# A change to a kernel

A Trainium2 kernel in raw Bass. Each change is traced through the code before it is run; then its result is given, and at the end why.

## The inputs

The reference program's inputs, by name, type and shape:

~~~text
x: float32 [2, 48, 48, 384]
L0_conv_in_proj_w: float32 [768, 384]
L0_conv_conv_w: float32 [768, 1, 3, 3]
L0_conv_conv_b: float32 [768]
L0_conv_x_proj_weight: float32 [4, 44, 192]
L0_conv_dt_projs_weight: float32 [4, 192, 12]
L0_conv_dt_projs_bias: float32 [4, 192]
L0_conv_A_logs: float32 [768, 16]
L0_conv_Ds: float32 [768]
L0_conv_out_norm_w: float32 [768]
L0_conv_out_norm_b: float32 [768]
L0_conv_out_proj_w: float32 [384, 768]
L1_conv_W_qkv: float32 [384, 1152]
L1_conv_gp_w: float32 [20, 384]
L1_conv_t_param: float32 [1]
L1_conv_W_proj: float32 [384, 384]
L3_conv_qkv_w: float32 [384, 1152]
L3_conv_qkv_b: float32 [1152]
L3_conv_proj_w: float32 [384, 384]
L3_conv_proj_b: float32 [384]
L3_conv_rel_pos_h: float32 [63, 64]
L3_conv_rel_pos_w: float32 [63, 64]
~~~

## The kernel

This version passes the check below. Parts that the changes do not touch are left out, as marked.

~~~python
import concourse.bass as bass
from concourse import mybir
from contextlib import ExitStack
F32 = mybir.dt.float32
BF16 = mybir.dt.bfloat16
ALU = mybir.AluOpType
ACT = mybir.ActivationFunctionType
AX = mybir.AxisListType
B, H, W, C = 2, 48, 48, 384
L = H * W
T = B * L
CT = C // 128
GN_GROUP = C // 32
# ... lines 14 to 21 left out
NH3, D3 = 6, 64
QT = L // 128
BY, BX = 8, 16
NBX = W // BX
HALF = H // BY // 2
BROW = NBX * 128
REL_W, REL_H = 3 * BX, 3 * HALF * BY
REL = REL_W + REL_H
class Phase:
# ... lines 31 to 35 left out
    def sb(self, name, shape, dt=F32):
        return self.stack.enter_context(self.nc.sbuf_tensor(f"{self.name}_{name}", shape, dt))
    def psum(self, name, shape, dt=F32):
        return self.stack.enter_context(self.nc.psum_tensor(f"{self.name}_{name}", shape, dt))
    def sem(self, name):
        s = self.nc.alloc_semaphore(f"{self.name}_{name}")
        self.sems.append(s)
        return s
# ... lines 44 to 57 left out
        ps = [ph.psum(f"ps{r}", [128, CT, 128]) for r in range(2)]
# ... lines 59 to 96 left out
def to_tokens(nc, xc, out, ident):
    with Phase(nc, "tt") as ph:
# ... lines 99 to 101 left out
        ps = [ph.psum(f"ps{r}", [128, CT, 128]) for r in range(2)]
        s_idn, s_turned, s_copied = (ph.sem(n) for n in ("idn", "turned", "copied"))
        s_chn = [ph.sem(f"chn{r}") for r in range(2)]
        s_out = [ph.sem(f"out{r}") for r in range(2)]
        xc_v = xc.rearrange("(t p) (n w) -> n p t w", p=128, w=128)
        out_v = out.rearrange("(n p) c -> n p c", p=128)
        with nc.Block() as block:
# ... lines 109 to 145 left out
            def _(act):
# ... lines 147 to 150 left out
                for r in range(2):
                    act.wait_ge(s_out[r], 16 * (T // 256))
def rows_first(ap):
    return ap.rearrange("p (b y x) -> p y b x", b=NBX, y=BY)
def group_norm(nc, tag, xc, xn, gmat, blocks=False, eps=1e-5):
    NCH = 6
    NPIECE = L // BROW if blocks else 1
    with Phase(nc, f"gn{tag}") as ph:
# ... lines 159 to 169 left out
        ps = ph.psum("ps", [128, 2, CT, B])
        s_gm, s_mv, s_mean, s_spread, s_var, s_std, s_xn, s_out, s_link = (
# ... lines 172 to 175 left out
        with nc.Block() as block:
            @block.sync
            def _(sp):
# ... lines 179 to 181 left out
                for t in range(CT):
                    sp.wait_ge(s_xn, B * NPIECE * (t + 1))
                    sp.dma_start(xn_v[t], xo[:, t, :, :]).then_inc(s_out, 16)
                sp.wait_ge(s_out, 16 * CT)
            @block.vector
            def _(dve):
# ... lines 188 to 210 left out
                for t in range(CT):
                    for b in range(B):
                        for s, w in spans(L, L // NPIECE):
# ... lines 214 to 216 left out
                            dve.tensor_scalar(dst, src, mean[:, t, b:b + 1], rstd[:, t, b:b + 1],
                                              ALU.subtract, ALU.mult).then_inc(s_xn, 1)
# ... lines 219 to 248 left out
def conv_inputs(nc, xn, w_in, params, ident, u):
    PE_TAPS, V_TAPS = 3, 6
    with Phase(nc, "ci") as ph:
# ... lines 252 to 261 left out
        s_w, s_zero, s_projected, s_placed, s_diag, s_conv, s_taps, s_silu, s_out0, s_out1 = (
            ph.sem(n) for n in "w zero in pad diag conv taps u out0 out1".split())
        s_out = [s_out0, s_out1]
        s_x = [ph.sem(f"x{t}") for t in range(CT)]
        units = [(k, kind) for k in range(K) for kind in range(KINDS)]
        with nc.Block() as block:
            @block.sync
            def _(sp):
# ... lines 270 to 275 left out
                for n, (k, kind) in enumerate(units):
                    sp.wait_ge(s_silu, NC0 * (n + 1))
                    sp.dma_start(u[n], ut[:, n % 2, :]).then_inc(s_out[n % 2], 16)
                for r in range(2):
                    sp.wait_ge(s_out[r], 16 * len(units) // 2)
# ... lines 281 to 357 left out
            def _(act):
                act.wait_ge(s_zero, 1)
                act.wait_ge(s_w, 48)
                def place(n, chunks):
                    for c in chunks:
# ... lines 363 to 367 left out
                        act.activation(pad[:, n % 2, 8 * c + 1:8 * c + 9, 1:W + 1],
                                       pi[m % 2][:, :].rearrange("p (y x) -> p y x", x=W), ACT.Copy).then_inc(s_placed, 1)
                def finish(n, chunks):
                    k, kind = units[n]
                    if n >= 2:
                        act.wait_ge(s_out[n % 2], 16 * (n // 2))
# ... lines 374 to 385 left out
def scan_inputs(nc, u, w_x, w_dt, params, dt_out, du_out, b_out, c_out):
# ... lines 387 to 389 left out
    WC = 512
    parts = spans(L, WC)
    NP = len(parts)
    RING = 3
    units = [(k, t) for k in range(K) for t in range(KINDS)]
    with Phase(nc, "si") as ph:
# ... lines 396 to 402 left out
        rest = ph.sb("rest", [96, 2, WC])
# ... lines 404 to 410 left out
        ps = ph.psum("ps", [128, 8, WC])
# ... lines 412 to 421 left out
        with nc.Block() as block:
            @block.sync
            def _(sp):
# ... lines 425 to 429 left out
                for j, (k, t) in enumerate(units):
                    if t == 0:
                        sp.wait_ge(s_cd, NP * (k + 1))
                        sp.dma_start(c_out[HB * k:HB * (k + 1), :], cd[0:HB, k % 2, :]).then_inc(s_c_out, 16)
                        sp.wait_ge(s_part2, NP * (k + 1))
# ... lines 435 to 440 left out
                    if t == KINDS - 1 and k + 2 < K:
                        sp.wait_ge(s_xdbl, NP * (k + 1))
# ... lines 443 to 452 left out
            def _(pe):
                pe.wait_ge(s_const, 48)
                def x_dbl(k):
                    pe.wait_ge(s_u[k % 2], 16 * (k // 2 + 1))
                    for c, (at, w) in enumerate(parts):
                        m = NP * k + c
                        if m >= RING:
                            pe.wait_ge(s_cd, m - RING + 1)
                            pe.wait_ge(s_part0, m - RING + 1)
                            pe.wait_ge(s_rest, m - RING + 1)
# ... lines 463 to 466 left out
                def dt_rows(k, t):
                    j = KINDS * k + t
                    pe.wait_ge(s_cd, NP * (k + 1))
# ... lines 470 to 481 left out
            def _(act):
                act.wait_ge(s_const, 48)
                act.wait_ge(s_turn, 1)
                def rows(k):
# ... lines 486 to 489 left out
                    for c, (at, w) in enumerate(parts):
                        m = NP * k + c
                        act.wait_ge(s_xdbl, m + 1)
                        act.activation(bp[0][64:64 + HB, at:at + w], bank(c)[64:64 + HB, 0:w], ACT.Copy).then_inc(s_part0, 1)
                        act.activation(cd[0:D0 + ND, k % 2, at:at + w], bank(c)[0:D0 + ND, 0:w], ACT.Copy).then_inc(s_cd, 1)
                        act.wait_ge(s_rest, m + 1)
                        act.activation(bp[1][64:64 + HB, at:at + w], rest[64:64 + HB, c % 2, 0:w],
                                       ACT.Copy).then_inc(s_part1, 1)
# ... lines 498 to 521 left out
            def _(dve):
                def rows(k):
                    for c, (at, w) in enumerate(parts):
# ... lines 525 to 528 left out
                        dve.tensor_tensor(rest[64:64 + HB, c % 2, 0:w], bank(c)[64:64 + HB, 0:w],
                                          bp[0][64:64 + HB, at:at + w], ALU.subtract).then_inc(s_rest, 1)
                        dve.wait_ge(s_part1, m + 1)
                        dve.tensor_tensor(bp[2][64:64 + HB, at:at + w], rest[64:64 + HB, c % 2, 0:w],
                                          bp[1][64:64 + HB, at:at + w], ALU.subtract).then_inc(s_part2, 1)
# ... lines 534 to 558 left out
def selective_scan(nc, u, dt_in, du_in, b_in, c_in, params, sel, ident, y):
    HB = B * NS
    TH = 3
    HL = L // TH
# ... lines 563 to 567 left out
    with Phase(nc, "ss") as ph:
# ... lines 569 to 579 left out
        ps = ph.psum("ps", [128, 8, 512])
# ... lines 581 to 583 left out
        s_pb, s_out = ([ph.sem(f"{n}{r}") for r in range(2)] for n in ("pb", "out"))
# ... lines 585 to 592 left out
        with nc.Block() as block:
            @block.sync
            def _(sp):
# ... lines 596 to 598 left out
                def rows(k):
                    sp.dma_start(pb[:, k % 2, :], b_in[k]).then_inc(s_pb[k % 2], 16)
                def piece(j, h, dst, src):
                    part = slice(HL * h, HL * (h + 1))
                    sp.dma_start(dst[:, j % 2, part], src[j, :, part]).then_inc(s_tile[j % 2][h], 16)
# ... lines 604 to 611 left out
                def store(g):
                    sp.wait_ge(s_y_taken, g + 1)
                    j, h = g // TH, g % TH
                    sp.dma_start(y[j, :, HL * h:HL * (h + 1)], yt[:, g % 2, :]).then_inc(s_out[g % 2], 16)
# ... lines 616 to 640 left out
                for r in range(2):
                    sp.wait_ge(s_out[r], 16 * (len(thirds) // 2))
# ... lines 643 to 704 left out
            def _(act):
# ... lines 706 to 708 left out
                act.activation(a_rate[:, :, :, :], a_exp[:, :, :, :], ACT.Copy, scale=-1.0).then_inc(s_rate, 1)
# ... lines 710 to 715 left out
                def take(g):
                    act.wait_ge(s_gathered, NS * (g + 1) + RING)
                    if g >= 2:
                        act.wait_ge(s_out[g % 2], 16 * (g // 2))
                    act.activation(yt[:, g % 2, :], y_ps, ACT.Copy).then_inc(s_y_taken, 1)
# ... lines 721 to 774 left out
def norm_project(nc, y, norm_w, norm_b, w_out, xc, out, eps=1e-5):
    NT = CI // 128
    with Phase(nc, "np") as ph:
# ... lines 778 to 792 left out
        (s_w, s_ones, s_turned, s_mean, s_centred, s_squared, s_var, s_std, s_rstd, s_scaled, s_affine, s_projected, s_sum, s_out) = (
            ph.sem(n) for n in "w ones turned mean yc sq var std rstd scaled yn o sum out".split())
        s_y_loaded = [ph.sem(f"y{r}") for r in range(2)]
        s_x = [ph.sem(f"x{b}") for b in range(B)]
        N = B * NC0
# ... lines 798 to 802 left out
        with nc.Block() as block:
            @block.sync
            def _(sp):
# ... lines 806 to 816 left out
                for b in range(B):
                    sp.wait_ge(s_sum, CT * NC0 * (b + 1))
                    sp.dma_start(out_v[b], x[:, b, :, :]).then_inc(s_out, 16)
                sp.wait_ge(s_out, 16 * B)
# ... lines 821 to 830 left out
            def _(dve):
# ... lines 832 to 846 left out
                def center(m):
# ... lines 848 to 851 left out
                    for j in range(NT):
                        dve.tensor_tensor(yc[:, m % 3, j, :], yr[:, j, c * CH:(c + 1) * CH], pm[:, :],
                                          ALU.subtract).then_inc(s_centred, 1)
# ... lines 855 to 947 left out
def box_similarity(nc, xc, xn, out, band, norm):
# ... lines 949 to 953 left out
    with Phase(nc, "box") as ph:
# ... lines 955 to 967 left out
        both = ph.sb("both", [128, CW])
# ... lines 969 to 973 left out
        s_band, s_zero, s_padded, s_sum1, s_sum2, s_num, s_pe, s_div, s_link, s_pool = (
            ph.sem(n) for n in "band zero padded sum1 sum2 num pe div link pool".split())
        s_xin = [ph.sem(f"xin{r}") for r in range(2)]
        s_res = [ph.sem(f"res{r}") for r in range(2)]
        s_out = [ph.sem(f"out{r}") for r in range(2)]
# ... lines 979 to 981 left out
        with nc.Block() as block:
            @block.sync
            def _(sp):
# ... lines 985 to 992 left out
                for u, (b, t) in enumerate(units):
                    sp.wait_ge(s_done, NCH * (u + 1))
                    sp.dma_start(out_v[b, t], xres[:, u % 2, :]).then_inc(s_out[u % 2], 16)
                    if u + 2 < len(units):
                        sp.wait_ge(s_out[u % 2], 16 * (u // 2 + 1))
                        sp.dma_start(xres[:, u % 2, :], xc_v[units[u + 2][0], units[u + 2][1]])\
                          .then_inc(s_res[u % 2], 16)
                for r in range(2):
                    sp.wait_ge(s_out[r], 16 * (len(units) // 2))
# ... lines 1002 to 1019 left out
            def _(act):
# ... lines 1021 to 1028 left out
                for u, (b, t) in enumerate(units):
# ... lines 1030 to 1034 left out
                    act.activation(pad[:, u % 2, :, LO:LO + W], x, ACT.Copy).then_inc(s_padded, 1)
# ... lines 1036 to 1099 left out
SWP = 384
# ... lines 1101 to 1108 left out
def project_split(nc, tag, xn, w, scale, bias, parts, plain):
    with Phase(nc, f"ps{tag}") as ph:
# ... lines 1111 to 1116 left out
        rest = ph.sb("rest", [128, 2, SWP])
        ps = [ph.psum(f"ps{r}", [128, SWP]) for r in range(2)]
        s_aff, s_mm, s_y, s_p0, s_rest, s_p1, s_p2 = (
            ph.sem(n) for n in "affine matmul y part0 rest part1 part2".split())
# ... lines 1121 to 1128 left out
        with nc.Block() as block:
            @block.sync
            def _(sp):
# ... lines 1132 to 1137 left out
                def body(j, i, r):
                    if not (isinstance(j, int) and j == 0):
                        sp.wait_ge(s_mm, NB * j)
                        sp.dma_start(wt[:, 1 - r, :, :], w_v[j + 1]).then_inc(s_w[1 - r], 16)
                    for b in range(B):
                        sp.wait_ge(s_p2, NB * j + NCP * (b + 1))
# ... lines 1144 to 1152 left out
            def _(pe):
                for t in range(CT):
                    pe.wait_ge(s_x[t], 16)
                def body(j, i, r):
                    pe.wait_ge(s_w[r], 16 * i + 16)
                    for c in range(NB):
# ... lines 1159 to 1162 left out
                        last.then_inc(s_mm, 1)
                pairs(pe, JOBS, body)
            @block.vector
            def _(dve):
                dve.sem_inc(s_y, 2)
                dve.wait_ge(s_aff, 32)
                def plain_chunk(j, i, r, c):
# ... lines 1170 to 1172 left out
                    dve.wait_ge(s_mm, NB * j + (c + 1))
                    dve.tensor_scalar(y[:, r, b, k * SWP:(k + 1) * SWP], ps[c % 2][:, :], cols(bi[:, :], 1)[:, j, :],
                                      cols(sc[:, :], 1)[:, j, :], ALU.add, ALU.mult).then_inc(s_y, 1)
                def rest_chunk(j, r, c):
                    b, k = c // NCP, c % NCP
                    dve.wait_ge(s_p0, NB * j + (c + 1))
                    if c >= 2 or not (isinstance(j, int) and j == 0):
                        dve.wait_ge(s_p2, NB * j + (c - 1))
                    dve.tensor_tensor(rest[:, c % 2, :], y[:, r, b, k * SWP:(k + 1) * SWP],
                                      p[0][:, r, b, k * SWP:(k + 1) * SWP], ALU.subtract).then_inc(s_rest, 1)
# ... lines 1183 to 1190 left out
            def _(act):
                def body(j, i, r):
                    for c in range(NB):
                        b, k = c // NCP, c % NCP
                        part = slice(k * SWP, (k + 1) * SWP)
                        act.wait_ge(s_y, NB * j + (c + 3))
                        act.activation(p[0][:, r, b, part], y[:, r, b, part], ACT.Copy).then_inc(s_p0, 1)
                        act.wait_ge(s_rest, NB * j + (c + 1))
                        act.activation(p[1][:, r, b, part], rest[:, c % 2, :], ACT.Copy).then_inc(s_p1, 1)
                pairs(act, JOBS, body)
            @block.gpsimd
            def _(pool):
                def body(j, i, r):
                    for c in range(NB):
                        b, k = c // NCP, c % NCP
                        part = slice(k * SWP, (k + 1) * SWP)
                        pool.wait_ge(s_p1, NB * j + (c + 1))
                        pool.tensor_tensor(p[2][:, r, b, part], rest[:, c % 2, :], p[1][:, r, b, part],
                                           ALU.subtract).then_inc(s_p2, 1)
# ... lines 1210 to 1219 left out
def values(nc, tag, xn, w, bias, v, nh, dh):
    with Phase(nc, f"va{tag}") as ph:
# ... lines 1222 to 1226 left out
        ps = [ph.psum(f"ps{r}", [128, C]) for r in range(2)]
        s_w, s_xs, s_mm, s_vs = (ph.sem(n) for n in "w xs matmul vs".split())
        s_x = [ph.sem(f"x{b}") for b in range(B)]
        s_out = [ph.sem(f"out{r}") for r in range(2)]
        x_t = x[:, :, :].rearrange("p t (b n w) -> p t b n w", w=128, b=B)
        v_v = v.rearrange("(b h) p t d -> b t p h d", b=B)
        with nc.Block() as block:
            @block.sync
            def _(sp):
# ... lines 1236 to 1241 left out
                def body(b, i, r):
                    sp.wait_ge(s_vs, QT * b + 2 * i + (r + 3))
                    sp.dma_start(v_v[b, 2 * i + r], vs[:, r, :].rearrange("p (h d) -> p h d", d=dh))\
                      .then_inc(s_out[r], 16)
                tiles(sp, body)
                for r in range(2):
                    sp.wait_ge(s_out[r], 16 * (B * QT // 2))
            @block.gpsimd
            def _(pool):
                def body(b, i, r):
                    pool.wait_ge(s_x[b], 16)
                    pool.wait_ge(s_mm, QT * b + 2 * i + (r + 1))
# ... lines 1254 to 1256 left out
            def _(pe):
                pe.sem_inc(s_mm, 2)
                pe.wait_ge(s_w, 32)
                def body(b, i, r):
# ... lines 1261 to 1265 left out
                    last.then_inc(s_mm, 1)
                tiles(pe, body)
            @block.vector
            def _(dve):
                dve.sem_inc(s_vs, 2)
                dve.wait_ge(s_w, 32)
                def body(b, i, r):
                    dve.wait_ge(s_mm, QT * b + 2 * i + (r + 3))
                    if b or not isinstance(i, int):
                        dve.wait_ge(s_out[r], 16 * (QT // 2 * b + i))
                    dve.tensor_tensor(vs[:, r, :], ps[r][:, :], bi[:, :], ALU.add).then_inc(s_vs, 1)
                tiles(dve, body, peel=True)
def project_out(nc, tag, att, w, bias, xc, out, sums=None, inverse=None):
    with Phase(nc, f"po{tag}") as ph:
# ... lines 1280 to 1283 left out
        ps = [ph.psum(f"ps{r}", [128, SWP]) for r in range(2)]
        s_w, s_mm, s_sum, s_out = (ph.sem(n) for n in "w matmul sum out".split())
# ... lines 1286 to 1288 left out
        if sums is not None:
            nhb = sums.shape[0]
            rows = B * C // nhb
# ... lines 1292 to 1294 left out
            s_zin, s_zrec, s_zout, s_scaled = (ph.sem(n) for n in "zin zrec zout scaled".split())
# ... lines 1296 to 1298 left out
        with nc.Block() as block:
            @block.sync
            def _(sp):
# ... lines 1302 to 1311 left out
                for b in range(B):
                    sp.dma_start(a[:, :, b, :], att_v[b]).then_inc(s_a[b], 16)
                    if sums is not None:
                        for h in range(nhb // B):
                            at = h * rows
                            sp.dma_start(inv[at % 128:at % 128 + rows, at // 128, b, :],
                                         inverse[nhb // B * b + h].partition_broadcast(rows)).then_inc(s_inv[b], 16)
                    sp.dma_start(x[:, :, b, :], xc_v[b]).then_inc(s_x[b], 16)
                for b in range(B):
                    sp.wait_ge(s_sum, NB * (b + 1) + 2)
                    sp.dma_start(out_v[b], x[:, :, b, :]).then_inc(s_out, 16)
                sp.wait_ge(s_out, 16 * B)
# ... lines 1324 to 1329 left out
            def _(pe):
                pe.wait_ge(s_w, 32)
                def body(b, i, m):
# ... lines 1333 to 1342 left out
                    last.then_inc(s_mm, 1)
                chunks(pe, body)
            @block.vector
            def _(dve):
# ... lines 1347 to 1357 left out
                def body(b, i, m):
# ... lines 1359 to 1364 left out
                    if sums is not None:
                        old = xo.rearrange("p (y b x) -> p y b x", b=NBX, y=BY)
                        pieces = [(old[:, :, k], rows_first(new)[:, :, k]) for k in range(NBX)]
                    dve.wait_ge(s_mm, NB * b + 2 * CT * i + (m + 1))
# ... lines 1369 to 1372 left out
def group_weights(nc, q, gpd, t_param, parts, ident):
    HP = NH1 * GP // 2
    TG = 4 * GP
    N = B * QT
    with Phase(nc, "gw") as ph:
        gp = ph.sb("gp", [128, CT, TG])
        idn = ph.sb("idn", [128, 128])
        qs = ph.sb("qs", [128, 2, CT, 128])
# ... lines 1381 to 1388 left out
        rest = ph.sb("rest", [HP, 2, 128])
        p = [ph.sb(f"p{a}", [HP, 2, T], BF16) for a in range(3)]
        ps = [ph.psum(f"ps{r}", [128, NH1, GP]) for r in range(2)]
        pt = [ph.psum(f"pt{r}", [128, 2, 128]) for r in range(2)]
        (s_c, s_t, s_tlink, s_tact, s_log, s_top, s_d, s_e, s_s, s_rs, s_g, s_turn, s_p0, s_rest, s_p1, s_p2) = (
            ph.sem(n) for n in ("const t tlink tact logits top d exp sum rsum g turned part0 rest part1 "
                                "part2").split())
        s_q = [ph.sem(f"q{r}") for r in range(2)]
        s_out = ph.sem("out")
        q_v = q.rearrange("(b c p) (t w) -> b t p c w", b=B, p=128, w=128)
        out_v = parts.rearrange("a (b f p) n -> a f p b n", b=B, f=2)
        def at(a, n):
            return p[a][:, :, :].rearrange("p f (n w) -> p f n w", w=128)[:, :, n, :]
        def staggered(eng, front, back):
            front(0, 0, 0)
            with eng.Fori(0, N // 2 - 1) as i:
# ... lines 1405 to 1408 left out
            front(N - 1, N // 2 - 1, 1)
            back(N - 2, N // 2 - 1, 0)
            back(N - 1, N // 2 - 1, 1)
        with nc.Block() as block:
            @block.sync
            def _(sp):
# ... lines 1415 to 1417 left out
                def body(n, i, r):
                    sp.wait_ge(s_log, n + 1)
                    sp.dma_start(qs[:, r, :, :], q_v[n // QT, n % QT]).then_inc(s_q[r], 16)
                pairs(sp, N, body)
                sp.wait_ge(s_p2, N + 1)
                for a in range(3):
                    for f in range(2):
                        sp.dma_start(out_v[a, f], p[a][:, f, :].rearrange("p (b n) -> p b n", b=B)).then_inc(s_out, 16)
                sp.wait_ge(s_out, 96)
            @block.tensor
            def _(pe):
                pe.sem_inc(s_log, 2)
                pe.wait_ge(s_c, 48)
                def logits(n, i, r):
                    pe.wait_ge(s_q[r], 16 * i + 16)
                    pe.wait_ge(s_d, n + 1)
                    for c in range(CT):
                        last = pe.matmul(ps[r][:, 4 * c:4 * c + 4, :], qs[:, r, c, :], gp[:, c, :],
                                         start=True, stop=True, skip_group_check=True)
                    last.then_inc(s_log, 1)
                def turn(n, i, r):
                    pe.wait_ge(s_g, n + 1)
                    pe.wait_ge(s_rest, n + 1)
# ... lines 1441 to 1446 left out
            def _(dve):
                chain = [0]
                dve.sem_inc(s_d, 2)
                dve.sem_inc(s_rest, 2)
# ... lines 1451 to 1462 left out
                def front(n, i, r):
                    dve.wait_ge(s_log, n + 3)
                    dve.tensor_reduce(top[:, r, :], ps[r][:, :, :], AX.X, ALU.max).then_inc(s_top, 1)
                    dve.wait_ge(s_top, n + 1)
                    dve.tensor_tensor(d[:, r, :, :], ps[r][:, :, :],
                                      top[:, r, :].unsqueeze(2).to_broadcast([128, NH1, GP]),
                                      ALU.subtract).then_inc(s_d, 1)
                def back(n, i, r):
                    dve.wait_ge(s_e, n + 1)
                    dve.tensor_reduce(s[:, :], e[:, r, :, :], AX.X, ALU.add).then_inc(s_s, 1)
                    dve.wait_ge(s_s, n + 1)
                    dve.reciprocal(r_s[:, :], s[:, :]).then_inc(s_rs, 1)
                    dve.wait_ge(s_rs, n + 1)
                    dve.tensor_tensor(g[:, r, :, :], e[:, r, :, :],
                                      r_s[:, :].unsqueeze(2).to_broadcast([128, NH1, GP]), ALU.mult).then_inc(s_g, 1)
                    dve.wait_ge(s_p0, n + 1)
                    dve.wait_ge(s_p2, n + 1)
                    dve.tensor_tensor(rest[:, :, :], pt[r][0:HP, :, :], at(0, n), ALU.subtract).then_inc(s_rest, 1)
                staggered(dve, front, back)
            @block.scalar
            def _(act):
                act.wait_ge(s_c, 48)
                act.activation(mt[:, :], tv[:, :], ACT.Abs).then_inc(s_tact, 1)
                act.wait_ge(s_tact, 1)
                act.activation(et[:, :], mt[:, :], ACT.Exp, scale=-1.0).then_inc(s_tact, 1)
                act.wait_ge(s_tact, 2)
                act.activation(lt[:, :], et[:, :], ACT.Ln, bias=1.0).then_inc(s_tact, 1)
                act.wait_ge(s_t, 1)
                def front(n, i, r):
                    act.wait_ge(s_d, n + 3)
                    act.activation(e[:, r, :, :], d[:, r, :, :], ACT.Exp, scale=rt[:, :]).then_inc(s_e, 1)
                def back(n, i, r):
                    act.wait_ge(s_turn, n + 1)
                    act.activation(at(0, n), pt[r][0:HP, :, :], ACT.Copy).then_inc(s_p0, 1)
                    act.wait_ge(s_rest, n + 3)
                    act.activation(at(1, n), rest[:, :, :], ACT.Copy).then_inc(s_p1, 1)
                staggered(act, front, back)
            @block.gpsimd
            def _(pool):
                pool.sem_inc(s_p2, 1)
                def body(n, i, r):
                    pool.wait_ge(s_p1, n + 1)
                    pool.tensor_tensor(at(2, n), rest[:, :, :], at(1, n), ALU.subtract).then_inc(s_p2, 1)
# ... lines 1506 to 1615 stand in the diff
def in_heads(eng, n, first, step, last):
    def step_at(i, u, rolled):
        s = 3 * i + u
        step(Head(s + 1, (u + 1) % 3, i + (u + 1) // 3), Head(s, u, i), rolled)
    first(Head(0, 0, 0))
    rounds = (n - 1) // 3
    with eng.Fori(0, rounds) as i:
        for u in range(3):
            step_at(i, u, True)
    for u in range(n - 1 - 3 * rounds):
        step_at(rounds, u, False)
    last(Head(n - 1, (n - 1) % 3, (n - 1) // 3))
def gated_attention(nc, nhb, dh, loads, score_sets, gate, v_dram, att_out, bias_dram, identb):
    SW = 464
    chunks = spans(L, SW)
    NC = len(chunks)
    AHEAD = 6
    CHUNKS = QT * NC
    G = 128 // dh
    OW = L // G
    NO = 2
    OS = OW // NO
    SCORE_A, SCORE_B, GATE, O_BANK = range(0, 2), range(2, 4), range(4, 6), 6
    NA, NB, WB = len(SCORE_A), len(SCORE_B), 3
    EB = NC
    bias_rows = score_sets[0][2]
    with Phase(nc, "at1") as ph:
        ops = {n: ph.sb(n, [128, 3, L], BF16) for n in loads}
        v = ph.sb("v", [128, 3, QT, dh])
        idb = ph.sb("idb", [128, 128], BF16)
        junk = ph.sb("junk", [128, NA, SW], BF16)
        e = ph.sb("e", [128, EB, SW])
        w = ph.sb("w", [128, WB, L])
        vs = ph.sb("vs", [128, WB, dh])
        nmax = ph.sb("nmax", [128, QT, NC])
        zsum = ph.sb("zsum", [128, QT, NC])
        nm = ph.sb("nm", [128, QT])
        diff = ph.sb("diff", [128, QT, NC])
        ediff = ph.sb("ediff", [128, QT, NC])
        ze = ph.sb("ze", [128, QT, NC])
        z = ph.sb("z", [128, QT])
        lnz = ph.sb("lnz", [128, QT])
        bias = ph.sb("bias", [128, QT])
        rest = ph.sb("rest", [128, QT])
# ... lines 1660 to 1667 left out
        ps = ph.psum("ps", [128, 8, 512])
        (s_const, s_scored, s_max_taken, s_exped, s_diff, s_ediff, s_link, s_sum, s_log, s_bias_parts, s_turn, s_turned, s_bias_out,
         s_bias_row, s_keys_scored, s_gate, s_keys_exped, s_weighted, s_values, s_output, s_output_taken, s_stored, s_dsum, s_drec, s_output_stored, s_bias_stored, s_id,
         s_warm, s_begun, s_zero) = (ph.sem(n) for n in (
             "const scoresA maxed exped diff ediff link zsum lnz bparts turn turned biasout "
             "brow scoresB gate expB weighted vscaled outprod osb stored dsum drec ofree bfree id "
             "warm begun zero").split())
# ... lines 1675 to 1679 left out
        def part(c):
            return slice(chunks[c][0], chunks[c][0] + chunks[c][1])
        def nothing(*_):
            pass
        def steps(eng, run, sums=nothing, logs=nothing, turn=nothing, flush=nothing, begin=nothing,
# ... lines 1685 to 1706 left out
            def head(n):
                return Head(n, n % 3, n // 3)
            step(head(0), None, None)
            step(head(1), head(0), None)
            for n in range(2, nhb):
                step(head(n), head(n - 1), head(n - 2))
            step(None, head(nhb - 1), head(nhb - 2))
            step(None, None, head(nhb - 1))
        with nc.Block() as block:
            @block.sync
            def _(sp):
# ... lines 1718 to 1720 left out
                def load(s, r):
                    for name, parts in loads.items():
                        for dram, part, n, at in parts:
                            src = dram[part].rearrange("(h r) n -> h r n", r=n)[s]
# ... lines 1725 to 1758 left out
            def _(pe):
# ... lines 1760 to 1762 left out
                def product(out, lhs, rhs, rows, buf, tile, c, start, stop):
                    return pe.matmul(out, cols(ops[lhs][0:rows, buf, :], 128)[:, tile, :],
                                     ops[rhs][0:rows, buf, part(c)], start=start, stop=stop)
# ... lines 1766 to 1769 left out
                def score(h, t, c):
                    pe.wait_ge(s_exped, CHUNKS * h.n + NC * t + (c + 1))
                    for n, (q, k, rows) in enumerate(score_sets):
                        last = product(bank(SCORE_A, t, c), q, k, rows, h.buf, t, c, n == 0, n == len(score_sets) - 1)
                    last.then_inc(s_scored, 1)
                def keys(h, t, c):
                    pe.wait_ge(s_keys_exped, CHUNKS * h.n + NC * t + (c + 1))
                    for n, (q, k, rows) in enumerate(score_sets):
                        last = product(bank(SCORE_B, t, c), k, q, rows + (3 if n == 0 else 0), h.buf, t, c, n == 0,
# ... lines 1779 to 1794 left out
                def run(a, ta, b, tb, tiles, opening):
                    for n in range(NC * tiles):
# ... lines 1797 to 1802 left out
                        if not b:
                            continue
# ... lines 1805 to 1826 left out
            def _(act):
# ... lines 1828 to 1853 left out
                def turn(one, h):
                    act.wait_ge(s_turn, one.n + 1)
                    act.wait_ge(s_bias_stored, one.n + 1)
                    act.activation(bturned[:, :], tps, ACT.Copy).then_inc(s_turned, 1)
                steps(act, run, sums=sums, logs=logs, turn=turn)
            @block.vector
            def _(dve):
# ... lines 1861 to 1869 left out
                def weigh(h, t, c):
# ... lines 1871 to 1875 left out
                    dve.scalar_tensor_tensor(w[:, t % WB, part(c)], bank(GATE, t, c), 1.0,
# ... lines 1877 to 1892 left out
                def run(a, ta, b, tb, tiles, opening):
                    for k in range(tiles):
                        for c in range(NC):
# ... lines 1896 to 1899 left out
                            if not b:
                                continue
# ... lines 1902 to 1908 left out
                def sums(one):
# ... lines 1910 to 1912 left out
                    dve.tensor_tensor(diff[:, :, :], nm[:, :].unsqueeze(2).to_broadcast([128, QT, NC]),
                                      nmax[:, :, :], ALU.subtract).then_inc(s_diff, 1)
# ... lines 1915 to 1917 left out
                def logs(one):
                    dve.wait_ge(s_log, one.n + 1)
                    link(one, 3, dve.tensor_tensor(bias[:, :], nm[:, :], lnz[:, :], ALU.subtract))
                    link(one, 4, dve.tensor_copy(bparts[:, 0 * QT:1 * QT], bias[:, :]))
                    link(one, 5, dve.tensor_tensor(rest[:, :], bias[:, :], bparts[:, 0 * QT:1 * QT], ALU.subtract))
                    link(one, 6, dve.tensor_copy(bparts[:, 1 * QT:2 * QT], rest[:, :]))
                    dve.tensor_tensor(bparts[:, 2 * QT:3 * QT], rest[:, :], bparts[:, 1 * QT:2 * QT],
                                      ALU.subtract).then_inc(s_bias_parts, 1)
# ... lines 1926 to 1933 left out
def relative_attention(nc, nhb, dh, q, k, plain_q, plain_k, rel_w, rel_h, v_dram, att_out, sum_out, bias_dram, ind, ind_a, identb):
    SW = 384
    QC = 768
    NQ = L // QC
    TQ = QC // 128
# ... lines 1939 to 1948 left out
    VAR = 2 * NBX
    XQ, XH, XR = 0, dh, dh + 2 * BY
    NR = 128 - XR
    YR, YQ, YW = 0, dh - NR, 2 * dh - NR
    NY = YW + 2 * BX
    HROWS = HALF * BY
    A_BANK, B_BANK, O_BANK = 0, 2, 6
    units = [(h, c) for h in range(nhb) for c in range(NQ)]
    with Phase(nc, "at3") as ph:
        xs = ph.sb("xs", [128, 2, NKC, QC], BF16)
        ys = ph.sb("ys", [NY, 2, NBX, QC], BF16)
# ... lines 1960 to 1963 left out
        rel = ph.sb("rel", [REL + 3, 2, VAR, QC], BF16)
# ... lines 1965 to 1972 left out
        rest = ph.sb("rest", [128, TQ])
# ... lines 1974 to 1977 left out
        ps = ph.psum("ps", [128, 8, 512])
        tps = ps[:, :, :].bitcast(BF16)[:, A_BANK, 0:128]
        (s_const, s_zero, s_scored, s_max_taken, s_link, s_bias_parts, s_turn, s_turned, s_bias_out, s_keys_scored,
         s_exped, s_acc, s_output, s_output_taken, s_zprod, s_zsb) = (ph.sem(n) for n in (
             "const zero scored maxed link bparts turn turned biasout keys exp acc outprod osb sumprod zsb").split())
# ... lines 1983 to 1989 left out
        with nc.Block() as block:
            @block.sync
            def _(sp):
                sp.dma_start(idb[:, :], identb).then_inc(s_const, 16)
                sp.dma_start(indt[:, :], ind).then_inc(s_const, 16)
                for r in range(2):
                    sp.dma_start(kx[XH:XR, r, :], ind_a[0:2 * BY, :]).then_inc(s_const, 16)
                    sp.dma_start(ky[YW:NY, r, :], ind_a[2 * BY:, :]).then_inc(s_const, 16)
# ... lines 1998 to 2009 left out
                def load_scores(u):
                    h, c = units[u]
                    r, part = u % 2, slice(c * QC, (c + 1) * QC)
                    q0, q1 = (of_head(q[p], h)[:, part] for p in range(2))
# ... lines 2014 to 2017 left out
                    for half in range(2):
                        for a in range(2):
                            src = rel_h[h, half, HROWS * a:HROWS * (a + 1), part].rearrange("(i y) n -> y i n", y=BY)
                            sp.dma_start(xs[XH + BY * a:XH + BY * (a + 1), r, HALF * half:HALF * (half + 1), :], src)\
                              .then_inc(s_a[r], 16)
                    sp.dma_start(ys[YR:YR + dh - NR, r, :, :], again(q1[NR:dh], NBX)).then_inc(s_a[r], 16)
                    sp.dma_start(ys[YQ:YQ + dh, r, :, :], again(q0, NBX)).then_inc(s_a[r], 16)
                    sp.dma_start(ys[YW:NY, r, :, :], rel_w[h, :, 0:2 * BX, part].rearrange("b y n -> y b n")).then_inc(s_a[r], 16)
                def load_attend(u):
                    h, c = units[u]
                    r, part = u % 2, slice(c * QC, (c + 1) * QC)
# ... lines 2029 to 2094 left out
            def _(pe):
# ... lines 2096 to 2133 left out
                def keys(u, m):
                    h, c = units[u]
                    r, rk, b = u % 2, h % 2, QT * u + m
                    for sub in range(NSUB):
                        rows = slice(sub * dh, (sub + 1) * dh)
# ... lines 2139 to 2189 left out
            def _(act):
# ... lines 2191 to 2199 left out
                def take(u):
# ... lines 2201 to 2203 left out
                    act.activation(osb[:, u % 2, :], bank(O_BANK + u % 2), ACT.Copy).then_inc(s_output_taken, 1)
                def take_sums(u):
# ... lines 2206 to 2208 left out
                    act.activation(zsb[:, u % 2, :], ps[:, A_BANK + 1, 0:ZW], ACT.Copy).then_inc(s_zsb, 1)
# ... lines 2210 to 2219 left out
            def _(dve):
# ... lines 2221 to 2229 left out
                def bias(u):
# ... lines 2231 to 2240 left out
                    dve.tensor_tensor(bparts[:, 2 * TQ:3 * TQ], rest[:, :], bparts[:, 1 * TQ:2 * TQ],
                                      ALU.subtract).then_inc(s_bias_parts, 1)
# ... lines 2243 to 2270 left out
def network(nc, a, out):
# ... lines 2272 to 2276 left out
    split = dram("split", [3, 2 * B * C, L], BF16)
# ... lines 2278 to 2306 left out
    rel_w, rel_h = dram("rel_w", [B * NH3, NBX, REL_W, L], BF16), dram("rel_h", [B * NH3, 2, REL_H, L], BF16)
# ... lines 2308 to 2317 left out
def layouts(inputs):
    import numpy as np
    bfloat16 = mybir.dt.np(BF16)
# ... lines 2321 to 2323 left out
    group = np.arange(C) // GN_GROUP
# ... lines 2325 to 2344 left out
        for b, to, of in parts:
# ... lines 2346 to 2375 left out
    rows = np.minimum(2 * H - 2 - np.arange(2 * H - 1), i["L3_conv_rel_pos_h"].shape[0] - 1)
    a["rel_table"] = np.zeros((128, 2, 2 * H - 1, 128 // D3), f)
    for r in range(128 // D3):
        for s, table in enumerate((i["L3_conv_rel_pos_h"], i["L3_conv_rel_pos_w"])):
# ... lines 2380 to 2384 left out
    for part in range(3):
# ... lines 2386 to 2403 left out
~~~

## The check

Each version is built for the chip and then run in the instruction-level simulator with its race detector on. The run must end, and the outputs must be finite and agree with the reference within bounds. A version can fail by a data race, a semaphore race, a deadlock, NaN or inf, wrong values, a read of memory that it has not written, or a refusal by the build. The simulator fills memory that was never written with NaN and refuses most reads of bytes that still belong to an earlier tile.

## Change 1, to the kernel above

~~~diff
--- before.py
+++ after.py
@@ -1506,110 +1506,126 @@
                 pairs(pool, N, body)
 def relative(nc, q, relw, rel_w, rel_h):
     HEADS = 128 // D3
-    N = B * NH3 // HEADS
+    NP = NH3 // HEADS
+    ROWS = 8
+    NBLK = H // ROWS
+    GROUPS = [(b, s) for b in range(B) for s in (1, 0)]
+    HALVES = 2
+    N = len(GROUPS) * NBLK * NP
     with Phase(nc, "re") as ph:
         rel = ph.sb("rel", [128, 2, 2 * H - 1, HEADS])
-        qs = ph.sb("qs", [128, 2, L])
-        p = [[ph.sb(f"p{a}{r}", [HEADS * H, 2, L], BF16) for a in range(3)] for r in range(2)]
-        rest = ph.sb("rest", [HEADS * H, 2, 8, H])
-        ps = [ph.psum(f"ps{r}", [HEADS * H, 8, H]) for r in range(2)]
+        qs = ph.sb("qs", [128, B, NP, L])
+        p = [[ph.sb(f"p{a}{r}", [HEADS * H, NP, L], BF16) for a in range(3)] for r in range(2)]
+        rest = ph.sb("rest", [HEADS * H, 2, ROWS, H])
+        ps = ph.psum("ps", [HEADS * H, 2, ROWS, 256])
         s_rel, s_mm, s_p0, s_rest, s_p1, s_p2 = (ph.sem(n) for n in "rel matmul part0 rest part1 part2".split())
-        s_q = [ph.sem(f"q{r}") for r in range(2)]
+        s_q = [ph.sem(f"q{b}") for b in range(B)]
         s_out = [ph.sem(f"out{r}") for r in range(2)]
-        NC = 12
-        STORES = 3 * HEADS * (NBX + 2)
+        W_STORES, H_STORES = 3 * HEADS * NP * NBX, 3 * HEADS * NP * 2 * HALVES
         def by_column(ap):
             return ap.rearrange("p (r b y x) -> p b x r y", b=NBX, y=BY, x=BX)
-        def at(r, a, m):
-            if m < NC // 2:
-                return rows_first(p[r][a][:, 0, m * BROW:(m + 1) * BROW])
-            c = m - NC // 2
-            return by_column(p[r][a][:, 1, :])[:, c // 2, 8 * (c % 2):8 * (c % 2) + 8]
-        def of(ap, m):
-            return ap.rearrange("p k (b x) -> p k b x", b=NBX) if m < NC // 2 else \
-                ap.rearrange("p k (r y) -> p k r y", y=BY)
+        def unit(n):
+            g = n % NP
+            blk = n // NP % NBLK
+            group = n // NP // NBLK
+            return group, GROUPS[group][1], blk, g
+        def at(a, n):
+            group, s, blk, g = unit(n)
+            ap = p[group % 2][a][:, g, :]
+            if s == 0:
+                return rows_first(ap[:, blk * BROW:(blk + 1) * BROW])
+            return by_column(ap)[:, blk // 2, ROWS * (blk % 2):ROWS * (blk % 2) + ROWS]
+        def of(ap, n):
+            return ap.rearrange("p k (r y) -> p k r y", y=BY) if unit(n)[1] else \
+                ap.rearrange("p k (b x) -> p k b x", b=NBX)
+        def sums_of(n):
+            group, s, blk, g = unit(n)
+            return of(ps[:, n // NP % 2, :, g * H:(g + 1) * H], n)
         with nc.Block() as block:
             @block.sync
             def _(sp):
                 sp.dma_start(rel[:, :, :, :], relw).then_inc(s_rel, 16)
-                q_v = q.rearrange("(h p) n -> h p n", p=128)
-                for r in range(2):
-                    sp.dma_start(qs[:, r, :], q_v[r]).then_inc(s_q[r], 16)
-                for h in range(N):
-                    r = h % 2
-                    if h + 2 < N:
-                        sp.wait_ge(s_mm, NC * (h + 1))
-                        sp.dma_start(qs[:, r, :], q_v[h + 2]).then_inc(s_q[r], 16)
-                    for s in range(2):
-                        sp.wait_ge(s_p2, NC * h + NC // 2 * (s + 1))
-                        for a in range(3):
-                            for g in range(HEADS):
-                                head = HEADS * h + g
-                                rows = p[r][a][g::HEADS, s, :]
-                                if s == 0:
-                                    n = HALF * BY
-                                    for half in range(2):
-                                        sp.dma_start(rel_h[head, half, n * a:n * (a + 1), :],
-                                                     rows[n * half:n * (half + 1), :]).then_inc(s_out[r], 16)
-                                else:
+                q_v = q.rearrange("(b g p) n -> b p g n", b=B, p=128)
+                for b in range(B):
+                    sp.dma_start(qs[:, b, :, :], q_v[b]).then_inc(s_q[b], 16)
+                for group, (b, s) in enumerate(GROUPS):
+                    r = group % 2
+                    base = NBLK * NP * group
+                    if s == 1:
+                        sp.wait_ge(s_p2, base + NBLK * NP)
+                        for g in range(NP):
+                            for e in range(HEADS):
+                                head = NH3 * b + HEADS * g + e
+                                for a in range(3):
+                                    rows = p[r][a][e::HEADS, g, :]
                                     for bx in range(NBX):
                                         sp.dma_start(rel_w[head, bx, BX * a:BX * (a + 1), :],
                                                      rows[BX * bx:BX * (bx + 1), :]).then_inc(s_out[r], 16)
-                for r in range(2):
-                    sp.wait_ge(s_out[r], 16 * STORES * (N // 2))
+                        continue
+                    for i in range(HALVES):
+                        sp.wait_ge(s_p2, base + NBLK * NP * (i + 1) // HALVES)
+                        part = slice(i * L // HALVES, (i + 1) * L // HALVES)
+                        n = HALF * BY
+                        for g in range(NP):
+                            for e in range(HEADS):
+                                head = NH3 * b + HEADS * g + e
+                                for a in range(3):
+                                    rows = p[r][a][e::HEADS, g, part]
+                                    for half in range(2):
+                                        sp.dma_start(rel_h[head, half, n * a:n * (a + 1), part],
+                                                     rows[n * half:n * (half + 1), :]).then_inc(s_out[r], 16)
+                sp.wait_ge(s_out[0], 16 * B * W_STORES)
+                sp.wait_ge(s_out[1], 16 * B * H_STORES)
             @block.tensor
             def _(pe):
                 pe.wait_ge(s_rel, 16)
                 def table(s, pos):
                     return rel[:, s, H - 1 - pos:2 * H - 1 - pos, :].rearrange("p c g -> p (c g)")
-                for h in range(N):
-                    r = h % 2
-                    pe.wait_ge(s_q[r], 16 * (h // 2) + 16)
-                    for m in range(NC):
-                        s, n = m // (NC // 2), NC * h + m
-                        if n >= 2:
-                            pe.wait_ge(s_rest, n - 1)
-                        for k in range(8):
-                            pos = 8 * (m % (NC // 2)) + k
-                            at_q = rows_first(qs[:, r, m * BROW:(m + 1) * BROW])[:, k] if s == 0 else \
-                                by_column(qs[:, r, :])[:, pos // BX, pos % BX]
-                            last = pe.matmul(of(ps[m % 2][:, :, :], m)[:, k], table(s, pos), at_q,
+                for group, (b, s) in enumerate(GROUPS):
+                    if s == 1:
+                        pe.wait_ge(s_q[b], 16)
+                    for blk in range(NBLK):
+                        i = NBLK * group + blk
+                        if i >= 2:
+                            pe.wait_ge(s_rest, NP * (i - 1))
+                        for k in range(ROWS):
+                            pos = ROWS * blk + k
+                            if s == 0:
+                                at_q = qs[:, b, :, blk * BROW:(blk + 1) * BROW]\
+                                    .rearrange("p g (b y x) -> p y g b x", b=NBX, y=BY)[:, k]
+                            else:
+                                at_q = qs[:, b, :, :].rearrange("p g (r b y x) -> p b x g r y", b=NBX, y=BY, x=BX)[:, pos // BX, pos % BX]
+                            last = pe.matmul(ps[:, i % 2, k, 0:NP * H], table(s, pos), at_q,
                                              start=True, stop=True, skip_group_check=True)
                         last.then_inc(s_mm, 1)
             @block.scalar
             def _(act):
-                for h in range(N):
-                    r = h % 2
-                    if h >= 2:
-                        act.wait_ge(s_out[r], 16 * STORES * (h // 2))
-                    for m in range(NC):
-                        act.wait_ge(s_mm, NC * h + m + 1)
-                        act.activation(at(r, 0, m), of(ps[m % 2][:, :, :], m), ACT.Copy).then_inc(s_p0, 1)
+                for n in range(N):
+                    group, s, blk, g = unit(n)
+                    if n % (NP * NBLK) == 0 and group >= 2:
+                        act.wait_ge(s_out[group % 2], 16 * (H_STORES if group % 2 else W_STORES) * (group // 2))
+                    act.wait_ge(s_mm, n // NP + 1)
+                    act.activation(at(0, n), sums_of(n), ACT.Copy).then_inc(s_p0, 1)
             @block.vector
             def _(dve):
                 def split(n):
-                    h, m = n // NC, n % NC
                     dve.wait_ge(s_p0, n + 1)
                     if n >= 2:
                         dve.wait_ge(s_p2, n - 1)
-                    dve.tensor_tensor(of(rest[:, m % 2, :, :], m), of(ps[m % 2][:, :, :], m),
-                                      at(h % 2, 0, m), ALU.subtract).then_inc(s_rest, 1)
+                    dve.tensor_tensor(of(rest[:, n % 2, :, :], n), sums_of(n), at(0, n), ALU.subtract).then_inc(s_rest, 1)
                 def middle(n):
-                    h, m = n // NC, n % NC
                     dve.wait_ge(s_rest, n + 1)
-                    dve.tensor_copy(at(h % 2, 1, m), of(rest[:, m % 2, :, :], m)).then_inc(s_p1, 1)
+                    dve.tensor_copy(at(1, n), of(rest[:, n % 2, :, :], n)).then_inc(s_p1, 1)
                 split(0)
-                for n in range(1, N * NC):
+                for n in range(1, N):
                     split(n)
                     middle(n - 1)
-                middle(N * NC - 1)
+                middle(N - 1)
             @block.gpsimd
             def _(pool):
-                for h in range(N):
-                    for m in range(NC):
-                        pool.wait_ge(s_p1, NC * h + m + 1)
-                        pool.tensor_tensor(at(h % 2, 2, m), of(rest[:, m % 2, :, :], m), at(h % 2, 1, m),
-                                           ALU.subtract).then_inc(s_p2, 1)
+                for n in range(N):
+                    pool.wait_ge(s_p1, n + 1)
+                    pool.tensor_tensor(at(2, n), of(rest[:, n % 2, :, :], n), at(1, n), ALU.subtract).then_inc(s_p2, 1)
 class Head:
     def __init__(self, n, buf, turn):
         self.n, self.buf, self.turn = n, buf, turn
~~~

### Trace

1. The hunk, in order.
   - Constants: `NP`=3, `ROWS`=8, `NBLK`=6, `GROUPS`=[(0,1),(0,0),(1,1),(1,0)], `HALVES`=2, `N`=4·6·3=72.
   - Buffers: `qs` becomes [128,2,3,2304], each `p` tile [96,3,2304] BF16, `rest` keeps its size, and `ps` is one tensor [96,2,8,256].
   - Semaphores: `s_q` goes per batch; `s_out` now counts W or H stores.
   - Index helpers: `unit`, `at`, `of`, `sums_of`.
   - sync: two loads, then stores per group, with H stores in halves.
   - tensor: one matmul per position for three head pairs; `s_mm` rises once per block.
   - scalar, vector, gpsimd: flat loops over 72 units.

2. Space. Per partition, `rel` is 2·95·2·4=1520 B, `qs` 55296 B, six `p` tiles 6·13824=82944 B, and `rest` 3072 B. The sum is 142832 B, far below about 208 KiB. `ps` is 2·8·256·4=16384 B, exactly eight banks. Other phases allocate `[128, 8, 512]`, the same 16 KiB. Space closes.

3. Do the matmul operands fit? `ps[:, i % 2, k, 0:NP * H]` is 144 fp32, or 576 B, starting at k·1024 B within a half. Even k starts a bank and odd k starts its middle, so no output crosses a bank. The stationary operand has 48·2=96 columns, giving 96 output partitions. For s=0 the moving operand has free dims g,b,x = 3·3·16=144; for s=1 it has g,r,y = 3·6·8=144. Three free dims fit the 4-D operand layout that the Trainium skill's SBUF page gives. The output has one free dim and the moving operand three. Equal counts in unlike shapes already occur in `group_weights`, where the output is [128,4,GP] and the moving operand is `gp[:, c, :]` of 4·GP.

4. Do two products in one bank spoil each other's flags? Each has `start=True, stop=True` and nothing accumulates. The Trainium skill's PSUM page says `first_mm` clears bits, not data. The data of the even k survives the odd k.

5. Indices. For n=0, `unit` gives (0, 1, 0, 0); for n=31, n//3=10, so blk=4, group=1, s=0, g=1; for n=71, n//3=23, so blk=5, group=3, g=2. The PE writes half `i % 2` with i=6·group+blk, and `sums_of` reads half `n // NP % 2`, the same number. For n=31 both are half 0. Columns g·48 to g·48+47 hold that pair.
   With s=1, pos=8·blk+k. `pos // BX` equals blk//2 and `pos % BX` equals 8·(blk%2)+k, matching the slice in `at`. The shapes are 8·6·8 on both sides. With s=0, `rows_first` gives 8·3·16 and `of` gives the same. These agree.

6. Heads. The load view `"(b g p) n -> b p g n"` takes rows 384b+128g+p, holding heads 6b+2g and 6b+2g+1. Output partition 2c+e belongs to head e of the pair, and `p[r][a][e::HEADS, g, :]` picks its 48 rows. The destination `NH3 * b + HEADS * g + e` agrees. For W, three slices of 16 rows go to `rel_w`; for H, n=24, so `n * a:n * (a + 1)` ends at 72=REL_H and the source rows end at 48.

7. Is an H half stored before it is complete? For group 1, base=18; i=0 waits `s_p2` at 18+18//2=27, meaning local units 0 to 8, blocks 0 to 2 of all pairs. Its slice is columns 0:1152 = three blocks of 384. i=1 waits 36 and takes 1152:2304. For group 3, base=54 and the waits are 63 and 72. W needs every column because its blocks are interleaved, and it waits for base+18. The part0 and part1 writes precede part2 through `s_p0`, `s_rest`, `s_p1`, `s_p2`.

8. Store counts and reuse of `p`. W issues 3·2·3·3=54 DMAs per group, equal to `W_STORES`. H issues 2·3·2·3·2=72, equal to `H_STORES`. Group 2 at n=36 waits `s_out[0]` ≥ 864; group 3 at n=54 waits `s_out[1]` ≥ 1152. Could later increments satisfy either wait early? Group 2 stores wait for `s_p2` 54, which needs ACT past that very wait; the same holds for group 3. So each wait sees only its own earlier group. DVE and Pool writes to the reused set follow ACT's part0 through the chain. The final waits are 1728 and 2304, the exact totals.

9. Loads. Each `s_q[b]` gets one increment of 16, and the PE waits at s=1, group 0 or 2. Group 1 or 3 runs afterwards on the same PE with the same b. `qs` is never overwritten, which closes the removed reload wait.

10. PSUM reuse by the PE. At i=2 it waits `s_rest` ≥ 3, so units 0, 1, 2 have been read by DVE, and each DVE read followed ACT's through `s_p0`. At i=12 it waits 33, covering units 30 to 32 of i=10. At i=23 it waits 66, units 63 to 65 of i=21. Halves occupy disjoint groups of four banks, so writes never share a bank with a live read.

11. `rest`. Split(2) waits `s_p2` ≥ 1, so Pool has finished unit 0, and middle(0) came before through `s_p1`. Split(71) waits 70, covering unit 69 of the same slot. Middle(n) waits `s_rest` ≥ n+1, so a DVE read after a DVE write is guarded. Unit n is written to `rest` before Pool reads it.

12. Deadlock? For the first block: PE raises `s_mm` to 1, ACT does units 0 to 2, DVE does split 0, split 1, middle 0, then split 2 after Pool's unit 0. `s_rest` reaches 3 and i=2 may start, while i=1 needed nothing. ACT at group 2 needs W stores that depend on `s_p2` 18 only. In the sync order, H halves of group 1 precede group 2's W; the second half's `s_p2` 36 needs middle(35), which DVE issues after split(36), so it needs ACT's unit 36, and that waits for group 0's W stores, which come earlier in the sync order. No cycle.

13. ACT and DVE on the same banks. After unit 0, `s_p0`=1 releases DVE's split(0), while ACT proceeds to unit 1 with `act.wait_ge(s_mm, n // NP + 1)`, again 1. Both read half 0, banks 0 to 3, on the same quadrants, at columns 0:48 and 48:96 of each row. Before the change, consecutive units lay in different tensors; now three share the banks. The Trainium skill's PSUM page says that reads against reads of one bank and quadrant collide on silicon too. No printed wait separates them, so this stays open as a chip hazard. As an ordinary data race it is harmless: both accesses are reads of finished data. Whether the check's bank rule counts two reads is not shown.

14. Engine legality. ACT and DVE take one PSUM tensor input each; Pool touches `rest` and `p` only. Reads spanning four banks are allowed by the Trainium skill's advanced details page. The narrow outputs go to SBUF.

15. Weighing. Counts, indices, space and every write-involving order close. The only open fault is step 13, ACT and DVE reading the same banks; if the detector counts read against read, it would be met from the first block as a bank conflict. The riskiest new write, the PE refilling a half, is closed by `pe.wait_ge(s_rest, NP * (i - 1))`. The forecast leans to a pass, with B as the live alternative.

Verdict before the run: it passes the check (chance of passing: 64 in 100).

### Result

The version failed with a data race.

~~~text
PsumBankConflict: PSUM bank conflict (core 0): DVE READ(re_ps) and the earlier Activation READ(re_ps) both use PSUM bank 0, partitions 0-31, and nothing orders them: the earlier instruction is Activation instruction #5874 and engine DVE is only synchronized with Activation instructions through #5872.
Prior Instruction I-71840 : ACT Activation wait:S[re_matmul]>=1 out=[dt.bfloat16@re_p00_set+4608:[[6912, 96], [1, 8], [384, 6], [16, 8]]] in=[dt.float32@re_ps_set+96:[[4096, 96], [256, 8], [1, 48]], 0, 1, 0] func=ActivationFunctionType.Copy  update:S[re_part0]++1
Current Instruction I-71984 : DVE TensorTensor wait:S[re_part0]>=1 out=[dt.float32@re_rest_set:[[768, 96], [1, 384]]] in=[dt.float32@re_ps_set:[[4096, 96], [256, 8], [1, 48]], dt.bfloat16@re_p00_set:[[6912, 96], [1, 8], [384, 6], [16, 8]]] op=AluOpType.subtract  update:S[re_rest]++1
~~~

## Trying a fix

Step 13 found it. DVE's current read, offset 0, is unit 0; Activation #5874, offset 96 = 2·48, is unit 2. `s_p0` at 1 orders DVE only through #5872. Within a block, ACT must wait for the preceding unit's `s_rest`.

~~~diff
--- before.py
+++ after.py
@@ -1606,4 +1606,6 @@
                         act.wait_ge(s_out[group % 2], 16 * (H_STORES if group % 2 else W_STORES) * (group // 2))
                     act.wait_ge(s_mm, n // NP + 1)
+                    if n % NP:
+                        act.wait_ge(s_rest, n)
                     act.activation(at(0, n), sums_of(n), ACT.Copy).then_inc(s_p0, 1)
             @block.vector
~~~

Inside a block, ACT now reads unit n after DVE's split(n-1); at a block's first unit it reads the other half, whose refill already waited for `s_rest`. Split(n) still needs only `s_p0` n+1 and `s_p2` n-1, from earlier units, so no cycle appears. The next `s_rest` increment follows ACT's wait through `s_p0`. No space or store count moves. The main risk is a second fault that the first one hid. Chance of passing: 88 in 100.

The patched version passed the check.

The pass confirms the cause and shows no second fault; the patched version was not run on a chip. The patch cures the fault. It gives up ACT's read of unit n overlapping DVE's split(n-1) inside a block.

"ACT must wait" is too strong: making split(n) wait for `s_p0` of its whole block would also order the reads. "from earlier units" is wrong for `s_p0` at n+1, which unit n itself raises.

## Why change 1 failed

The rule comes from the Trainium skill's PSUM page: two engines must not access one PSUM bank in the same quadrant unordered, even if both only read.

In the passing kernel `ps0` and `ps1` took one bank each, and unit n+1 used the other.

A chip would be harmed when both reads are in one bank and quadrant at the same time: the page measured ScalarE-read against VectorE-read raising `PSUM_COLLISION`, mostly with wrong data. This kernel on a chip: not run.

The trace in hindsight. Step 13 reached the fault and step 15 discounted it. Step 13 said "Whether the check's bank rule counts two reads is not shown" and called the accesses harmless as an ordinary data race. The check runs with its race detector on, and the PSUM page that step 13 cited includes reads against reads. With no separating wait found, a failure by a data race should have ranked first.

Step 13 noted that consecutive units once lay in different tensors, but did not follow the rest of that protection: the old PE wait `pe.wait_ge(s_rest, n - 1)` also kept ACT's unit n+2 behind DVE's unit n. The new `pe.wait_ge(s_rest, NP * (i - 1))` orders only whole blocks, which step 10 checked for PE writes and not for ACT reads against DVE reads inside a block. The patched version adds that order.

The counts of step 8 hold: 54 and 72 stores, waits of 864 and 1152, totals of 1728 and 2304.

To carry over. When a change packs several units into PSUM banks that earlier held one unit each, check every pair of accesses by two different engines to one bank and quadrant for an ordering wait, TensorE writes and two reads included, even at disjoint columns.
